# A change to a kernel

A Trainium2 kernel in raw Bass. Each change is traced through the code before it is run; then its result is given, and at the end why.

## The inputs

From the reference program:

~~~python
kernel_name = 'mk_adaln_d1_jaxref_r8_2db6c0'
_drawn_inputs = setup_inputs
def setup_inputs(seed: int=0):
    np.random.seed(seed)
    _w = jnp.asarray
    def _L0_attn_setup():
        import jax, jax.numpy as jnp
        import numpy as np
        BH = 32
        BW = 32
        key = jax.random.key(seed)
        k1, k2, k3, k4 = jax.random.split(key, 4)
        B, S, K, N = (2, 256, 512, 512)
        data = jax.random.normal(k1, (B, S, K), dtype=jnp.float32)
        weight = jax.random.normal(k2, (N, K), dtype=jnp.float32) * 0.02
        bias = jax.random.normal(k3, (N,), dtype=jnp.float32) * 0.02
        Nb, Kb = (N // BH, K // BW)
        block_on = jax.random.uniform(k4, (Nb, Kb)) < 0.3
        mask = jnp.repeat(jnp.repeat(block_on, BH, axis=0), BW, axis=1).astype(jnp.int32)
        return {'data': data, 'mask': mask, 'weight': weight, 'bias': bias}
    _L0_attn_in = _L0_attn_setup()
    def _L0_ffn_setup():
        import jax, jax.numpy as jnp
        import numpy as np
        DIM = 512
        HID = 1376
        R = 16
        SCALING = 32.0 / 16.0
        def _lora_linear(x, w, a, b):
            base = jnp.einsum('bsd,od->bso', x, w)
            low = jnp.einsum('bsr,or->bso', jnp.einsum('bsd,rd->bsr', x, a), b)
            return base + low * SCALING
        key = jax.random.key(seed)
        ks = jax.random.split(key, 10)
        s_in = 1.0 / np.sqrt(DIM)
        s_hid = 1.0 / np.sqrt(HID)
        return {'x': jax.random.normal(ks[0], (4, 256, DIM), jnp.float32), 'w1': jax.random.normal(ks[1], (HID, DIM), jnp.float32) * s_in, 'w3': jax.random.normal(ks[2], (HID, DIM), jnp.float32) * s_in, 'w2': jax.random.normal(ks[3], (DIM, HID), jnp.float32) * s_hid, 'lora_A1': jax.random.normal(ks[4], (R, DIM), jnp.float32) * s_in, 'lora_B1': jax.random.normal(ks[5], (HID, R), jnp.float32) * 0.02, 'lora_A3': jax.random.normal(ks[6], (R, DIM), jnp.float32) * s_in, 'lora_B3': jax.random.normal(ks[7], (HID, R), jnp.float32) * 0.02, 'lora_A2': jax.random.normal(ks[8], (R, HID), jnp.float32) * s_hid, 'lora_B2': jax.random.normal(ks[9], (DIM, R), jnp.float32) * 0.02}
    _L0_ffn_in = _L0_ffn_setup()
    _L0_c = _w((lambda *s: np.random.randn(*s).astype(np.float32) * 0.05)(2, 512))
    _L0_wmod = _w((lambda *s: np.random.randn(*s).astype(np.float32) * 0.05)(512, 6 * 512) * 512 ** (-0.5))
    _d = {'L0_attn_data': _L0_attn_in['data'], 'L0_attn_mask': _L0_attn_in['mask'], 'L0_attn_weight': _L0_attn_in['weight'], 'L0_attn_bias': _L0_attn_in['bias'], 'L0_ffn_w1': _L0_ffn_in['w1'], 'L0_ffn_w3': _L0_ffn_in['w3'], 'L0_ffn_w2': _L0_ffn_in['w2'], 'L0_ffn_lora_A1': _L0_ffn_in['lora_A1'], 'L0_ffn_lora_B1': _L0_ffn_in['lora_B1'], 'L0_ffn_lora_A3': _L0_ffn_in['lora_A3'], 'L0_ffn_lora_B3': _L0_ffn_in['lora_B3'], 'L0_ffn_lora_A2': _L0_ffn_in['lora_A2'], 'L0_ffn_lora_B2': _L0_ffn_in['lora_B2'], 'L0_c': _L0_c, 'L0_wmod': _L0_wmod}
    _x0 = _d['L0_attn_data']
    _d['L0_attn_data'] = jax.random.normal(jax.random.fold_in(jax.random.key(seed), 1), (2, 512, 512), dtype=_x0.dtype)
    del _x0
    return _d
def setup_inputs(seed=0):
    import zlib
    import numpy as np
    out = dict(_drawn_inputs(seed))
    spreads = {}
    factors = {'L0_attn_bias': 8.0}
    for name, (base, spread) in spreads.items():
        noise = np.random.default_rng([zlib.crc32(name.encode()), seed]).standard_normal(out[name].shape)
        drawn = base * np.exp(spread * noise) if base else spread * noise
        out[name] = jnp.asarray(drawn.astype(out[name].dtype))
    for name, factor in factors.items():
        out[name] = (out[name] * factor).astype(out[name].dtype)
    return out
~~~

## The kernel

This version passes the check below. Parts that the changes do not touch are left out, as marked.

~~~python
from contextlib import ExitStack
import numpy as np
import concourse.bass as bass
from concourse import mybir
P = 128
ALU = mybir.AluOpType
ACT = mybir.ActivationFunctionType
AX = mybir.AxisListType
F32 = mybir.dt.float32
F32R = mybir.dt.float32r
I32 = mybir.dt.int32
B, S, D, HID, R = 2, 512, 512, 1376, 16
BLOCK = 32
SCALING = 32.0 / 16.0
EPS = 1e-05
GATE_MIN = 0.25
KT = D // P
T = S // P
TILES = B * T
NORMS = 2 * TILES
HT = -(-HID // P)
WIDTH = [min(P, HID - j * P) for j in range(HT)]
NB = D // BLOCK
HALF = D // 2
SLOTS = 4
EARLY_TILES = 2
WARM_MATMULS = 26
RANKS = 4 * R
QUAD = 32
SHIFT_A, SCALE_A, GATE_A, SHIFT_F, SCALE_F, GATE_F = range(6)
# ... lines 31 to 34 left out
LORA_COLS = LORA_A2 + A2_COLS
LORA_EARLY = 3
LORA_CUTS = [(LORA_B13, LORA_B13 + 2 * P), (LORA_A13, LORA_A2 + P), (LORA_B2, LORA_B13),
             (LORA_B13 + 2 * P, LORA_A13), (LORA_A2 + P, LORA_COLS)]
LORA_A = (1, 4)
LORA_RAW = sum(hi - lo for lo, hi in LORA_CUTS[0:LORA_EARLY])
BLOCK_ONES, KEEP_B, KEEP_A = 0, P, P + 1
HALF_ON = P + 2
IDENT = P + 4
MOD_C = IDENT + P
CONST_COLS = MOD_C + B * KT
PASSES = [(0, 0), (1, 0), (0, 1), (1, 1)]
CHUNKS = 12
LOW_DVE = (8, 9, 10, 11)
X1_POOL = (0, 1, 2, 4, 5, 6, 7)
X2_POOL = (0, 1, 2, T, T + 2)
STEP_TURN = {3: 0, 4: 1, 5: 2, 6: 3}
MERGES = [("merge", r) for r in range(3 * HT)]
FIRST_MERGES = 2
FILL_TURN, FILL_COLS, FILL_H = 3, 3, 2
def side_jobs():
    jobs = [MERGES[2]]
    for s in range(HT):
        jobs += MERGES[3 * (s + 1):3 * (s + 2)]
        if s in STEP_TURN:
            jobs.append(("turn", STEP_TURN[s]))
    return jobs
SIDE_JOBS = side_jobs()
SIDE = {job: n for n, job in enumerate(SIDE_JOBS)}
def build(nc, x, mask, weight, bias, ffn, lora, wmod, consts, out):
# ... lines 65 to 67 left out
    with ExitStack() as ctx:
        def sb(name, shape, dt=F32, at=ctx):
            return at.enter_context(nc.sbuf_tensor(name, shape, dt))
        def sem(name):
            return ctx.enter_context(nc.semaphore(name))
# ... lines 73 to 84 left out
        shift = sb("shift", [P, 2, KT, B])
        one_plus = sb("one_plus", [P, 2, KT, B])
# ... lines 87 to 92 left out
        def weight_tiles(js, at):
            for j in js:
                up_hi.append(sb(f"w13_hi{j}", [P, KT, 2, WIDTH[j]], F32R, at))
                up_lo.append(sb(f"w13_lo{j}", [P, KT, 2, WIDTH[j]], F32R, at))
                down_hi.append(sb(f"w2_hi{j}", [P, D], F32R, at))
                down_lo.append(sb(f"w2_lo{j}", [P, D], F32R, at))
# ... lines 99 to 115 left out
            hbuf = sb("hbuf", [P, 2, S], at=early)
# ... lines 117 to 122 left out
        acc = [ctx.enter_context(nc.psum_tensor(f"acc{t}", [P, D], F32)) for t in range(T)]
        up_a = ctx.enter_context(nc.psum_tensor("up_a", [P, S], F32))
        up_b = ctx.enter_context(nc.psum_tensor("up_b", [P, S], F32))
        side = [ctx.enter_context(nc.psum_tensor(f"side{n}", [P, 512], F32)) for n in range(2)]
# ... lines 127 to 132 left out
        wmod_ga_loaded = sem("wmod_ga_loaded")
# ... lines 134 to 156 left out
        cols_ready = sem("cols_ready")
# ... lines 158 to 162 left out
        gate_row_ready = sem("gate_row_ready")
        gate_row_loaded = [sem(f"gate_row_loaded{b}") for b in range(B)]
        stats_ready = sem("stats_ready")
        moments_ready = sem("moments_ready")
        exponent_ready = sem("exponent_ready")
        variance_ready = sem("variance_ready")
        rstd_ready = sem("rstd_ready")
        centre_ready = sem("centre_ready")
        normed = sem("normed")
        normed_by_act = sem("normed_by_act")
        turned = sem("turned")
        h_ready = sem("h_ready")
        high_ready = sem("high_ready")
        low_by_pool = sem("low_by_pool")
        low_by_dve = sem("low_by_dve")
        attn_out = sem("attn_out")
        attn_gated = sem("attn_gated")
        x1_by_pool = sem("x1_by_pool")
        x1_by_dve = sem("x1_by_dve")
        b13_ready = sem("b13_ready")
        merge_out = sem("merge_out")
        merged = sem("merged")
        w_high_ready = sem("w_high_ready")
        w_ready = sem("w_ready")
        h1_out = sem("h1_out")
        silu_ready = sem("silu_ready")
        h3_out = sem("h3_out")
        g_ready = sem("g_ready")
# ... lines 191 to 197 left out
        def f32(ap):
            return ap.bitcast(F32)
        def weight_parts(r):
            j, n = divmod(r, 3)
            if n < 2:
                half = slice(n * KT // 2, (n + 1) * KT // 2)
                src = raw[:, r % SLOTS, 0:KT * WIDTH[j]].rearrange("p (k m n) -> p k m n", k=KT // 2, m=2)
                return src, up_hi[j][:, half], up_lo[j][:, half]
            return raw[0:WIDTH[j], r % SLOTS], down_hi[j][0:WIDTH[j]], down_lo[j][0:WIDTH[j]]
        def lora_place(n):
            start = sum(hi - lo for lo, hi in LORA_CUTS[n // LORA_EARLY * LORA_EARLY:n])
            return lora_raw[:, start:start + LORA_CUTS[n][1] - LORA_CUTS[n][0]]
        front = [up_a, up_b, *side]
        def turn_bank(q):
            i, k = divmod(q, KT)
            return (acc[k], (acc[1], acc[0], acc[2], acc[3])[k], (up_b, up_a, *side)[k])[i]
        def attn_bank(b, t):
            return acc[t] if b else front[t]
        def mask_bank(k):
            return acc[0] if k else side[0]
        def mod_bank(second):
            return up_a if second else up_b
        def merge_bank(r):
            return side[r] if r < FIRST_MERGES else side[SIDE[("merge", r)] % 2]
        def low_done(q):
            by_dve = sum(n in LOW_DVE for n in range(q + 1))
            return (low_by_dve, by_dve) if q in LOW_DVE else (low_by_pool, q + 1 - by_dve)
        def x1_done(n):
            by_pool = sum(m in X1_POOL for m in range(n + 1))
            return (x1_by_pool, by_pool) if n in X1_POOL else (x1_by_dve, n + 1 - by_pool)
        def x2_done(n):
            by_pool = sum(m in X2_POOL for m in range(n + 1))
            return (x2_by_pool, by_pool) if n in X2_POOL else (x2_by_dve, n + 1 - by_pool)
        def gate_rows_out(n):
            return (acc[0][:, P:2 * P], front[1][:, 0:P])[n]
        block = ctx.enter_context(nc.Block())
        @block.sync
        def _(sp):
            def load_x(b):
                for t in range(T):
                    sp.dma_start(xt[:, b, t], x_rows[b, :, t]).then_inc(x_loaded[b][t], 16)
            def load_attention(k):
                sp.dma_start(mask_sb[:, k], mask[:, k]).then_inc(mask_loaded[k], 16)
                sp.dma_start(wa[:, k], weight[:, k]).then_inc(wa_loaded[k], 16)
            def load_lora(n):
                lo, hi = LORA_CUTS[n]
                if n == LORA_EARLY:
                    sp.wait_ge(parts_ready, LORA_EARLY)
                sp.dma_start(lora_place(n), lora[:, lo:hi]).then_inc(lora_loaded[n], 16)
            def load_mod(lo, hi, loaded, ks=slice(0, KT)):
                sp.dma_start(wmod_sb[:, ks, lo * D:hi * D], wmod_rows[:, ks, lo * D:hi * D]).then_inc(loaded, 16)
            load_x(0)
            load_mod(SHIFT_A, GATE_A, wmod_a_loaded[0], slice(0, KT // 2))
            sp.dma_start(mask_sb[:, 0], mask[:, 0]).then_inc(mask_loaded[0], 16)
            load_mod(SHIFT_A, GATE_A, wmod_a_loaded[1], slice(KT // 2, KT))
            sp.dma_start(wa[:, 0], weight[:, 0]).then_inc(wa_loaded[0], 16)
            for k in range(1, KT):
                load_attention(k)
            load_mod(GATE_A, SHIFT_F, wmod_ga_loaded)
            load_x(1)
            load_lora(0)
            load_lora(1)
            load_mod(SHIFT_F, GATE_F, wmod_f_loaded)
            for r in range(3 * HT):
                if r == 2:
                    load_mod(GATE_F, GATE_F + 1, wmod_gf_loaded)
                    load_lora(2)
                elif r == 4:
                    for n in range(LORA_EARLY, len(LORA_CUTS)):
                        load_lora(n)
                if r >= SLOTS:
                    sp.wait_ge(w_ready, r - SLOTS + 1)
                sp.dma_start(raw[:, r % SLOTS], ffn[r]).then_inc(raw_loaded[r % SLOTS], 16)
            for b in range(B):
                sp.wait_ge(*((down_gated, T) if b else (gates_ready, 2)))
                for q in range(KT):
                    row = q * QUAD + b
# ... lines 275 to 282 left out
        def _(pool):
# ... lines 284 to 287 left out
            def root(n, count):
                pool.wait_ge(moments_ready, n + count)
                at = slice(n, n + count)
                nc.gpsimd.tensor_scalar(rstd[:, at], moments[:, at, 1], EPS, None, ALU.add
                                        ).then_inc(variance_ready, count)
                pool.wait_ge(variance_ready, n + count)
                nc.gpsimd.tensor_tensor(rstd[:, at], rstd[:, at], exponent[:, 0:count], ALU.pow
                                        ).then_inc(rstd_ready, count)
            def low(q):
                i, k = divmod(q, KT)
                b, _ = PASSES[i]
                pool.wait_ge(high_ready, q + 1)
                if q < CHUNKS:
                    pool.wait_ge(h_ready, q + 1)
                    src, tile = hbuf[:, q % 2], (slice(None), k)
                else:
                    src = work[:, k].rearrange("p (k s) -> p k s", k=KT)
                    tile = (slice(None), slice(None), slice(k * P, (k + 1) * P))
                nc.gpsimd.tensor_tensor(ht_lo[b][tile], src, f32(ht_hi[b][tile]), ALU.subtract
                                        ).then_inc(low_by_pool, 1)
            def spread(j):
                w = WIDTH[j]
                pool.wait_ge(parts_ready, 1 if j < 2 else len(LORA_CUTS))
                pool.wait_ge(half_on_ready, 1)
                if j:
                    pool.wait_ge(merge_out, 3 * (j - 1) + 2)
                for n in range(2):
                    nc.gpsimd.tensor_scalar(b13[:, n, 0:w],
                                            f32(parts[:, LORA_B13 + j * P:LORA_B13 + j * P + w]),
                                            half_on[:, n:n + 1], None, ALU.mult).then_inc(b13_ready, 1)
            def add_x1(n):
                b, t = divmod(n, T)
                pool.wait_ge(attn_gated, n + 1)
                nc.gpsimd.tensor_tensor(xt[:, b, t], mid[n % T], xt[:, b, t], ALU.add).then_inc(x1_by_pool, 1)
            def add_x2(n):
                b, t = divmod(n, T)
                pool.wait_ge(down_gated, n + 1)
                nc.gpsimd.tensor_tensor(xt[:, b, t], work[:, t], xt[:, b, t], ALU.add).then_inc(x2_by_pool, 1)
            def masked_weight_low(k):
                pool.wait_ge(wa_high_ready, k + 1)
                nc.gpsimd.tensor_tensor(wa_lo[k][:], wa[:, k], f32(wa_hi[k][:]), ALU.subtract).then_inc(wa_ready, 1)
            pool.wait_ge(ones_ready, 1)
            pool.wait_ge(exponent_ready, 1)
            root(0, 2)
            root(2, 2)
            pool.wait_ge(rstd_ready, 2)
            pool.wait_ge(bias_high_ready, 2)
            nc.gpsimd.tensor_tensor(bias_parts[QUAD:QUAD + 1], bias_raw[QUAD:QUAD + 1],
                                    f32(bias_parts[QUAD:QUAD + 1]), ALU.subtract).then_inc(bias_ready, 1)
            pool.wait_ge(bias_ready, 1)
            masked_weight_low(0)
            low(0)
            masked_weight_low(1)
            low(1)
            masked_weight_low(2)
            low(2)
            root(T, 2)
            root(T + 2, 2)
            masked_weight_low(3)
            low(3)
            low(KT)
            low(KT + 1)
            low(KT + 2)
            low(KT + 3)
            add_x1(0)
            add_x1(1)
            add_x1(2)
            root(2 * T, 2)
            root(2 * T + 2, 2)
            spread(0)
            spread(1)
            for n in range(T, TILES):
                if n in X1_POOL:
                    add_x1(n)
            spread(2)
            spread(3)
            root(3 * T, 2)
            root(3 * T + 2, 2)
            spread(4)
            spread(5)
            low(12)
            spread(6)
            low(13)
            spread(7)
            low(14)
            spread(8)
# ... lines 374 to 380 left out
        def _(act):
            act.dma_start(const[:], consts).then_inc(const_loaded, 16)
            for row in range(2):
                act.dma_start(bias_raw[row * QUAD:row * QUAD + 1], bias[row:row + 1]).then_inc(bias_loaded, 16)
            act.wait_ge(const_loaded, 16)
            act.wait_ge(silu_c_cleared, 1)
            nc.scalar.activation(silu_c[:, :, 0:B], const[:, MOD_C:MOD_C + B * KT].rearrange("p (k b) -> p k b", b=B),
                                 ACT.Silu).then_inc(silu_c_ready, 1)
            def bias_high():
                act.wait_ge(bias_loaded, 32)
                act.wait_ge(bias_cleared, 1)
                for row in range(2):
                    at = slice(row * QUAD, row * QUAD + 1)
                    nc.scalar.activation(bias_parts[at], bias_raw[at], ACT.Copy).then_inc(bias_high_ready, 1)
            def mod_evacuate(second):
                act.wait_ge(mod_out, 1 + second)
                nc.scalar.activation(mod_rows[:, second], mod_bank(second)[:, 0:HALF], ACT.Copy
                                     ).then_inc(mod_rows_ready, 1)
            def norm(n):
                i, t = divmod(n, T)
                act.wait_ge(centre_ready, 2 * i + 2)
                if i:
                    act.wait_ge(turned, KT * i)
                nc.scalar.activation(work[:, t], xt[:, PASSES[i][0], t], ACT.Identity, bias=centre[:, n:n + 1],
                                     scale=rstd[:, n:n + 1]).then_inc(normed_by_act, 1)
            def columns_of(q):
                i, k = divmod(q, KT)
                b, second = PASSES[i]
                return shift[:, second, k, b:b + 1], one_plus[:, second, k, b:b + 1]
            def high(q):
                i, k = divmod(q, KT)
                b, second = PASSES[i]
                act.wait_ge(turned, q + 1)
                if second:
                    act.wait_ge(attn_out, T * (b + 1))
                act.wait_ge(cols_ready, 1 + second)
                bias_col, scale = columns_of(q)
                nc.scalar.activation(ht_hi[b][:, k], turn_bank(q)[:], ACT.Identity, bias=bias_col, scale=scale
                                     ).then_inc(high_ready, 1)
            def whole(q):
                act.wait_ge(high_ready, q + 1)
                if q >= 2:
                    act.wait_ge(*low_done(q - 2))
                bias_col, scale = columns_of(q)
                nc.scalar.activation(hbuf[:, q % 2], turn_bank(q)[:], ACT.Identity, bias=bias_col, scale=scale
                                     ).then_inc(h_ready, 1)
            def modulate_tile(t):
                b, second = PASSES[3]
                act.wait_ge(turned, CHUNKS + t + 1)
                act.wait_ge(cols_ready, 2)
                src = side[SIDE[("turn", t)] % 2]
                for k in range(KT):
                    last = nc.scalar.activation(
                        work[:, t, k * P:(k + 1) * P], src[:, k * P:(k + 1) * P], ACT.Identity,
                        bias=shift[:, second, k, b:b + 1], scale=one_plus[:, second, k, b:b + 1])
                last.then_inc(h_ready, 1)
                act.wait_ge(h_ready, CHUNKS + t + 1)
                act.wait_ge(attn_out, TILES)
                nc.scalar.activation(ht_hi[b][:, :, t * P:(t + 1) * P], work[:, t].rearrange("p (k s) -> p k s", k=KT),
                                     ACT.Copy).then_inc(high_ready, 1)
            def weight_high(r):
                act.wait_ge(merged, r + 1)
                src, dst, _ = weight_parts(r)
                nc.scalar.activation(dst, src, ACT.Copy).then_inc(w_high_ready, 1)
            def gate_size(n):
                act.wait_ge(gate_out, n + 1)
                if n:
                    act.wait_ge(gates_ready, 1)
                nc.scalar.activation(gate_abs[:], gate_rows_out(n), ACT.Abs, scale=2.0
                                     ).then_inc(gate_abs_ready, 1)
            def gate_copy(b):
                act.wait_ge(spread_out, b + 1)
                act.wait_ge(block_on_ready, KT)
                nc.scalar.activation(gate_row_a[b], acc[2 + b][:], ACT.Copy).then_inc(gate_row_ready, 1)
            def lora_high(n):
                lo, hi = LORA_CUTS[n]
                act.wait_ge(lora_loaded[n], 16)
                nc.scalar.activation(parts[:, lo:hi], lora_place(n), ACT.Copy).then_inc(parts_high_ready, 1)
            def masked_weight_high(k):
                act.wait_ge(wa_masked, k + 1)
                nc.scalar.activation(wa_hi[k][:], wa[:, k], ACT.Copy).then_inc(wa_high_ready, 1)
            norm(2)
# ... lines 463 to 466 left out
            high(0)
            whole(0)
            masked_weight_high(1)
            high(1)
            whole(1)
            masked_weight_high(2)
            high(2)
            whole(2)
            masked_weight_high(3)
            high(3)
            whole(3)
            gate_size(0)
            norm(T + 2)
            norm(T + 3)
            gate_copy(0)
            gate_copy(1)
            high(4)
            whole(4)
            high(5)
            whole(5)
            high(6)
            whole(6)
            high(7)
            whole(7)
            lora_high(0)
            lora_high(1)
            lora_high(2)
            mod_evacuate(1)
            gate_size(1)
            norm(2 * T)
            norm(2 * T + 1)
            weight_high(0)
            weight_high(1)
            high(8)
            high(9)
            whole(8)
            high(10)
            high(11)
            whole(9)
            whole(10)
            whole(11)
            weight_high(2)
            for n in range(LORA_EARLY, len(LORA_CUTS)):
                lora_high(n)
            for s in range(B * HT):
                w = WIDTH[s % HT]
                more = s + 1 < HT
                act.wait_ge(h1_out, s + 1)
                if s:
                    act.wait_ge(g_low_ready, s)
                nc.scalar.activation(g[0:w], up_a[0:w], ACT.Silu).then_inc(silu_ready, 1)
                if more:
                    weight_high(3 * (s + 1))
                    weight_high(3 * (s + 1) + 1)
                act.wait_ge(g_ready, s + 1)
                nc.scalar.activation(g_hi[s % 2][0:w], g[0:w], ACT.Copy).then_inc(g_high_ready, 1)
                if more:
# ... lines 524 to 527 left out
        def _(dve):
            nc.vector.memset(f32(ht_lo[1][:, 0]), 1.0).then_inc(warm_ready, 1)
            def moment_place(n):
                return {2 * T + 2: 2 * T + 3, 2 * T + 3: 2 * T + 2}.get(n, n)
            def moment(n):
                i, t = divmod(n, T)
                b, second = PASSES[i]
                if second:
                    dve.wait_ge(*x1_done(T * b + t))
                else:
                    dve.wait_ge(x_loaded[b][t], 16)
                at = moment_place(n)
                if at >= 2:
                    dve.wait_ge(moments_ready, at - 1)
                nc.vector.bn_stats(stats[:, at % 2], xt[:, b, t]).then_inc(stats_ready, 1)
                dve.wait_ge(stats_ready, at + 1)
                nc.vector.bn_aggr(moments[:, n], stats[:, at % 2]).then_inc(moments_ready, 1)
            def norm(n):
                i, t = divmod(n, T)
                b, _ = PASSES[i]
                dve.wait_ge(rstd_ready, n + 1)
                if i:
                    dve.wait_ge(turned, KT * i)
                nc.vector.tensor_scalar(work[:, t], xt[:, b, t], moments[:, n, 0:1], rstd[:, n:n + 1],
                                        ALU.subtract, ALU.mult).then_inc(normed, 1)
            def centres(n):
                dve.wait_ge(rstd_ready, n + 2)
                at = slice(n, n + 2)
                nc.vector.scalar_tensor_tensor(centre[:, at], moments[:, at, 0], -1.0, rstd[:, at],
                                               ALU.mult, ALU.mult).then_inc(centre_ready, 2)
            def low(q):
                i, k = divmod(q, KT)
                b, _ = PASSES[i]
                dve.wait_ge(high_ready, q + 1)
                dve.wait_ge(h_ready, q + 1)
                nc.vector.tensor_tensor(ht_lo[b][:, k], hbuf[:, q % 2], f32(ht_hi[b][:, k]), ALU.subtract
                                        ).then_inc(low_by_dve, 1)
            def columns(second):
                dve.wait_ge(cols_out, 1 + second)
                src = up_a[:, second * HALF:(second + 1) * HALF].rearrange("p (c v h b) -> p v h c b", c=2, v=2, h=2)
                nc.vector.tensor_copy(shift[:, second].rearrange("p (h c) b -> p h c b", h=2), src[:, 0, :, :, 0:B])
                nc.vector.tensor_scalar(one_plus[:, second].rearrange("p (h c) b -> p h c b", h=2),
                                        src[:, 1, :, :, 0:B], 1.0, None, ALU.add).then_inc(cols_ready, 1)
            def mask_sum(k):
                dve.wait_ge(mask_loaded[k], 16)
                nc.vector.tensor_reduce(mask_part[:, k * NB:(k + 1) * NB],
                                        mask_sb[:, k].rearrange("p (n c) -> p n c", c=BLOCK),
                                        AX.X, ALU.add).then_inc(mask_summed, 1)
            def mask_weight(k):
                blocks = slice(k * NB, (k + 1) * NB)
                dve.wait_ge(mask_out, k + 1)
                nc.vector.tensor_scalar(block_on[:, blocks], mask_bank(k)[:, blocks], 0.0, None, ALU.is_gt
                                        ).then_inc(block_on_ready, 1)
                dve.wait_ge(block_on_ready, k + 1)
                dve.wait_ge(wa_loaded[k], 16)
                tile = wa[:, k].rearrange("p (n c) -> p n c", c=BLOCK)
                nc.vector.tensor_tensor(tile, tile, block_on[:, blocks].unsqueeze(2).broadcast_to([P, NB, BLOCK]),
                                        ALU.mult).then_inc(wa_masked, 1)
            def gates_of(n):
                dst = (gates_a, gates_f)[n]
                dve.wait_ge(gate_abs_ready, n + 1)
                nc.vector.tensor_scalar(dst[:], gate_rows_out(n), 0.0, -0.5, ALU.is_ge, ALU.add
                                        ).then_inc(gate_sign_ready, 1)
                dve.wait_ge(gate_sign_ready, n + 1)
                nc.vector.scalar_tensor_tensor(dst[:], gate_abs[:], 2 * GATE_MIN, dst[:], ALU.max, ALU.mult
                                               ).then_inc(gates_ready, 1)
            def lora_part(n):
                lo, hi = LORA_CUTS[n]
                keep = KEEP_A if n in LORA_A else KEEP_B
                dve.wait_ge(parts_high_ready, n + 1)
                nc.vector.scalar_tensor_tensor(parts[:, lo:hi], f32(parts[:, lo:hi]), const[:, keep:keep + 1],
                                               lora_place(n), ALU.mult, ALU.add).then_inc(parts_ready, 1)
            def attn_gate(n):
                b, t = divmod(n, T)
                dve.wait_ge(attn_out, n + 1)
                dve.wait_ge(gate_row_ready, b + 1)
                if b:
                    dve.wait_ge(*x1_done(n - T))
                nc.vector.tensor_tensor(mid[n % T], attn_bank(b, t)[:], gate_row_a[b], ALU.mult).then_inc(attn_gated, 1)
            def add_x1(n):
                b, t = divmod(n, T)
                dve.wait_ge(attn_gated, n + 1)
                nc.vector.tensor_tensor(xt[:, b, t], mid[n % T], xt[:, b, t], ALU.add).then_inc(x1_by_dve, 1)
            def merge(r):
                src, _, _ = weight_parts(r)
                rows = WIDTH[r // 3] if r % 3 == 2 else P
                cols = D if r % 3 == 2 else KT * WIDTH[r // 3]
                dve.wait_ge(raw_loaded[r % SLOTS], 16 * (r // SLOTS + 1))
                dve.wait_ge(merge_out, r + 1)
                w = raw[0:rows, r % SLOTS, 0:cols]
                nc.vector.scalar_tensor_tensor(w, merge_bank(r)[0:rows, 0:cols], SCALING, w,
                                               ALU.mult, ALU.add).then_inc(merged, 1)
            def weight_low(r):
                src, high, low_part = weight_parts(r)
                dve.wait_ge(w_high_ready, r + 1)
                nc.vector.tensor_tensor(low_part, src, f32(high), ALU.subtract).then_inc(w_ready, 1)
            def down_end(n):
                b, t = divmod(n, T)
                dve.wait_ge(down_out, n + 1)
                dve.wait_ge(gate_row_loaded[b], 16 * KT)
                if b:
                    dve.wait_ge(*x2_done(n - T))
                nc.vector.tensor_tensor(work[:, t], acc[t][:], gate_row[:], ALU.mult).then_inc(down_gated, 1)
                if n in X2_POOL:
                    return
                dve.wait_ge(down_gated, n + 1)
                nc.vector.tensor_tensor(xt[:, b, t], work[:, t], xt[:, b, t], ALU.add).then_inc(x2_by_dve, 1)
            moment(0)
            moment(1)
            moment(2)
            moment(3)
            dve.wait_ge(const_loaded, 16)
            nc.vector.tensor_copy(half_on[:], const[:, HALF_ON:HALF_ON + 2]).then_inc(half_on_ready, 1)
            norm(0)
            norm(1)
            centres(2)
            mask_sum(0)
            mask_weight(0)
            columns(0)
            mask_sum(1)
            mask_weight(1)
            mask_sum(2)
            mask_weight(2)
            mask_sum(3)
            mask_weight(3)
            gates_of(0)
            moment(4)
            moment(5)
            moment(6)
            moment(7)
            norm(T)
            norm(T + 1)
            centres(T + 2)
            lora_part(0)
            lora_part(1)
            for n in range(T):
                attn_gate(n)
            add_x1(3)
            moment(2 * T)
            moment(2 * T + 1)
            moment(2 * T + 3)
            moment(2 * T + 2)
            centres(2 * T)
            norm(2 * T + 2)
            norm(2 * T + 3)
            columns(1)
            gates_of(1)
            merge(0)
            merge(1)
            weight_low(0)
            weight_low(1)
            lora_part(2)
            for q in range(2 * KT, 3 * KT):
                low(q)
            merge(2)
            for n in range(T, 2 * T):
                attn_gate(n)
            for s in range(B * HT):
                w = WIDTH[s % HT]
                more = s + 1 < HT
                if s + 1 <= HT:
                    weight_low(3 * (s + 1) - 1)
                if more:
                    merge(3 * (s + 1))
                    merge(3 * (s + 1) + 1)
                    weight_low(3 * (s + 1))
                    weight_low(3 * (s + 1) + 1)
                dve.wait_ge(silu_ready, s + 1)
                dve.wait_ge(h3_out, s + 1)
                nc.vector.tensor_tensor(g[0:w], up_b[0:w], g[0:w], ALU.mult).then_inc(g_ready, 1)
                if more:
                    merge(3 * (s + 1) + 2)
# ... lines 700 to 710 left out
                    norm(n)
                    norm(n + 1)
                if s == HT:
                    for n in range(T):
                        down_end(n)
            for n in range(T, TILES):
                down_end(n)
        @block.tensor
        def _(pe):
            def free_side(job):
                n = SIDE[job]
                if n < 2:
                    pe.wait_ge(h_ready, CHUNKS - 1 + n)
                else:
                    kind, index = SIDE_JOBS[n - 2]
                    if kind == "turn":
                        pe.wait_ge(h_ready, CHUNKS + index + 1)
                    else:
                        pe.wait_ge(merged, index + 1)
                return side[n % 2]
            def turn(q):
                i, k = divmod(q, KT)
                pe.wait_ge(normed_by_act, 2 + 2 * i)
                pe.wait_ge(normed, 2 + 2 * i)
                if i == 1:
                    pe.wait_ge(h_ready, (2, 1, 3, 4)[k])
                    if k == 1:
                        pe.wait_ge(gates_ready, 1)
                    elif k > 1:
                        pe.wait_ge(gate_row_ready, k - 1)
                elif i == 2 and k < 2:
                    pe.wait_ge(attn_gated, T)
                    pe.wait_ge(cols_ready, 2)
                    pe.wait_ge(gates_ready, 2)
                elif i == 2:
                    pe.wait_ge(merged, k - 1)
                dst = turn_bank(q)
                for t in range(T):
                    last = nc.tensor.transpose(dst[:, t * P:(t + 1) * P], work[:, t, k * P:(k + 1) * P], ident)
                last.then_inc(turned, 1)
            def turn_tile(t):
                dst = free_side(("turn", t))
                pe.wait_ge(normed, 6 + t + 1)
                for k in range(KT):
                    last = nc.tensor.transpose(dst[:, k * P:(k + 1) * P], work[:, t, k * P:(k + 1) * P], ident)
                last.then_inc(turned, 1)
            def fill(count):
                for _ in range(count):
                    nc.tensor.matmul(side[1][:], ht_lo[1][:, 0, 0:P], ht_lo[1][:, 0], start=True, stop=True)
            def mod_rows_part(second, ks):
                for k in ks:
                    if second:
# ... lines 763 to 770 left out
                if KT - 1 in ks:
                    last.then_inc(mod_out, 1)
            def columns(second):
                pe.wait_ge(mod_rows_ready, 1 + second)
                for c in range(2):
                    at = second * HALF + c * P
                    last = nc.tensor.transpose(up_a[:, at:at + P], mod_rows[:, second, c * P:(c + 1) * P], ident)
                last.then_inc(cols_out, 1)
            def gate_rows(n):
# ... lines 780 to 783 left out
                else:
                    pe.wait_ge(wmod_ga_loaded, 16)
                    pe.wait_ge(block_on_ready, KT)
                for k in range(KT):
# ... lines 788 to 792 left out
            def gate_spread(b):
                pe.wait_ge(gates_ready, 1)
                pe.wait_ge(h_ready, 3 + b)
                for q in range(KT):
                    row = q * QUAD + b
                    last = nc.tensor.matmul(acc[2 + b][:, q * P:(q + 1) * P], ident[:, row:row + 1].broadcast_to([P, P]),
                                            gates_a[:], start=True, stop=True)
                last.then_inc(spread_out, 1)
            def mask_blocks(k):
                blocks = slice(k * NB, (k + 1) * NB)
                pe.wait_ge(mask_summed, k + 1)
                if k:
                    pe.wait_ge(block_on_ready, k)
                    pe.wait_ge(h_ready, 1)
                nc.tensor.matmul(mask_bank(k)[:, blocks], const[:, BLOCK_ONES:BLOCK_ONES + P], mask_part[:, blocks],
                                 start=True, stop=True).then_inc(mask_out, 1)
            def attend_bias(b):
                if b:
                    pe.wait_ge(gate_row_ready, B)
                    pe.wait_ge(h_ready, 2 * KT)
                for t in range(T):
                    nc.tensor.matmul(attn_bank(b, t)[:], ones[:], bias_parts[:], start=True, stop=False)
            def attend(b, k, m):
                if m == 0:
                    pe.wait_ge(high_ready, KT * b + k + 1)
                    if b == 0:
                        pe.wait_ge(wa_high_ready, k + 1)
# ... lines 820 to 822 left out
                else:
                    pe.wait_ge(*low_done(KT * b + k))
                h, w = ((ht_hi, wa_hi), (ht_hi, wa_lo), (ht_lo, wa_hi))[m]
                for t in range(T):
                    nc.tensor.matmul(attn_bank(b, t)[:], h[b][:, k, t * P:(t + 1) * P], w[k][:], start=False, stop=False)
            def attend_last(b):
                k = KT - 1
                pe.wait_ge(high_ready, KT * (b + 1))
                if b == 0:
                    pe.wait_ge(wa_ready, KT)
                pe.wait_ge(*low_done(KT * b + k))
                for t in range(T):
                    tile = slice(t * P, (t + 1) * P)
# ... lines 836 to 840 left out
            def merge(r):
                j, n = divmod(r, 3)
                w = WIDTH[j]
                if r < FIRST_MERGES:
                    pe.wait_ge(attn_gated, T)
                else:
                    free_side(("merge", r))
                dst = merge_bank(r)
                if n < 2:
                    pe.wait_ge(b13_ready, 2 * (j + 1))
                    for k in range(KT // 2):
                        at = LORA_A13 + (n * KT // 2 + k) * P
                        last = nc.tensor.matmul(dst[:, k * 2 * w:(k + 1) * 2 * w], parts[:, at:at + P],
                                                b13[:, :, 0:w], start=True, stop=True)
                else:
                    at, b2 = LORA_A2 + (j // 2) * P, LORA_B2 + j % 2 * D
                    last = nc.tensor.matmul(dst[0:w], parts[:, at:at + w], parts[:, b2:b2 + D], start=True, stop=True)
                last.then_inc(merge_out, 1)
            def up(s, n, dst, signal):
                b, j = divmod(s, HT)
                w = WIDTH[j]
                pe.wait_ge(w_high_ready, 3 * j + 2)
                for m, (w_part, h) in enumerate([(up_hi, ht_hi), (up_lo, ht_hi), (up_hi, ht_lo)]):
                    if m == 1:
                        pe.wait_ge(w_ready, 3 * j + 2)
                    for k in range(KT):
                        if s == 0 and m == 0:
                            pe.wait_ge(high_ready, 2 * KT + k + 1)
                        elif s == 0 and m == 2:
                            pe.wait_ge(*low_done(2 * KT + k))
                        last = nc.tensor.matmul(dst[0:w], w_part[j][:, k, n], h[b][:, k],
                                                start=(m == 0 and k == 0), stop=(m == 2 and k == KT - 1))
                last.then_inc(signal, 1)
            def down(s, t):
# ... lines 875 to 878 left out
                if j == 0:
                    pe.wait_ge(*((down_gated, t + 1) if b else (attn_gated, T + t + 1)))
                hi, lo = (h[s % 2][0:w, t * P:(t + 1) * P] for h in (g_hi, g_lo))
                nc.tensor.matmul(acc[t][:], hi, down_hi[j][0:w], start=(j == 0), stop=False)
# ... lines 883 to 900 left out
            pe.wait_ge(bias_ready, 1)
            pe.wait_ge(cols_ready, 1)
            pe.wait_ge(block_on_ready, 1)
            attend_bias(0)
# ... lines 905 to 939 left out
            turn(8)
            turn(9)
            turn(10)
            turn(11)
            attend_last(1)
            pe.wait_ge(parts_ready, LORA_EARLY)
            merge(2)
            for s in range(B * HT):
                more = s + 1 < HT
                if s == HT:
                    pe.wait_ge(high_ready, CHUNKS + T)
                    pe.wait_ge(low_by_pool, CHUNKS + T - len(LOW_DVE))
                pe.wait_ge(*((silu_ready, s) if s else (h_ready, CHUNKS - 1)))
                up(s, 0, up_a, h1_out)
                if more and s != 1:
                    merge(3 * (s + 1))
                    merge(3 * (s + 1) + 1)
                pe.wait_ge(*((g_ready, s) if s else (h_ready, CHUNKS)))
                up(s, 1, up_b, h3_out)
                if s == 1:
                    pe.wait_ge(parts_ready, len(LORA_CUTS))
                    merge(3 * (s + 1))
                    merge(3 * (s + 1) + 1)
                for t in range(T):
                    if s:
                        down(s - 1, t)
                    if t == 1 and more:
                        merge(3 * (s + 1) + 2)
                if s in STEP_TURN:
                    turn_tile(STEP_TURN[s])
            for t in range(T):
                down(B * HT - 1, t)
def launch_inputs(x, mask, weight, bias, w1, w3, w2, a1, b1, a3, b3, a2, b2, c, wmod):
    def by_feature(m):
        return m.reshape(KT, P, -1).transpose(1, 0, 2)
    ffn = np.zeros((3 * HT, P, D), np.float32)
    for j, w in enumerate(WIDTH):
        both = np.stack([by_feature(up[j * P:j * P + w].T) for up in (w1, w3)], axis=2)
        ffn[3 * j:3 * j + 2, :, 0:KT * w] = both.reshape(P, 2, KT * w).transpose(1, 0, 2)
        ffn[3 * j + 2, 0:w] = w2[:, j * P:j * P + w].T
    def stack(rows):
        return np.tile(rows, (RANKS // R, 1))
# ... lines 982 to 999 left out
    return {
# ... lines 1001 to 1003 left out
        "bias": np.tile(bias, (2, 1)),
# ... lines 1005 to 1009 left out
def kernel(L0_attn_data, L0_attn_mask, L0_attn_weight, L0_attn_bias, L0_ffn_w1, L0_ffn_w3, L0_ffn_w2,
# ... lines 1011 to 1019 left out
    for name, a in launch_inputs(*(np.asarray(g) for g in given)).items():
        a = np.ascontiguousarray(a)
        arrays[f"in_{name}"] = a
        args[name] = nc.dram_tensor(f"in_{name}", a.shape, mybir.dt.from_np(a.dtype), kind="ExternalInput").ap()
    out = nc.dram_tensor("out", (B, S, D), F32, kind="ExternalOutput").ap()
# ... lines 1025 to 1027 left out
~~~

## The check

Each version is built for the chip and then run in the instruction-level simulator with its race detector on. The run must end, and the outputs must be finite and agree with the reference within bounds. A version can fail by a data race, a semaphore race, a deadlock, NaN or inf, wrong values, a read of memory that it has not written, or a refusal by the build. The simulator fills memory that was never written with NaN and refuses most reads of bytes that still belong to an earlier tile.

## Change 1, to the kernel above

~~~diff
--- before.py
+++ after.py
@@ -46,6 +46,7 @@
 PASSES = [(0, 0), (1, 0), (0, 1), (1, 1)]
 CHUNKS = 12
 LOW_DVE = (8, 9, 10, 11)
+WHOLE_DVE = (9, 11)
 X1_POOL = (0, 1, 2, 4, 5, 6, 7)
 X2_POOL = (0, 1, 2, T, T + 2)
 STEP_TURN = {3: 0, 4: 1, 5: 2, 6: 3}
@@ -172,6 +173,7 @@
         normed_by_act = sem("normed_by_act")
         turned = sem("turned")
         h_ready = sem("h_ready")
+        h_by_dve = sem("h_by_dve")
         high_ready = sem("high_ready")
         low_by_pool = sem("low_by_pool")
         low_by_dve = sem("low_by_dve")
@@ -222,6 +224,9 @@
         def low_done(q):
             by_dve = sum(n in LOW_DVE for n in range(q + 1))
             return (low_by_dve, by_dve) if q in LOW_DVE else (low_by_pool, q + 1 - by_dve)
+        def h_done(q):
+            by_dve = sum(n in WHOLE_DVE for n in range(q + 1))
+            return (h_by_dve, by_dve) if q in WHOLE_DVE else (h_ready, q + 1 - by_dve)
         def x1_done(n):
             by_pool = sum(m in X1_POOL for m in range(n + 1))
             return (x1_by_pool, by_pool) if n in X1_POOL else (x1_by_dve, n + 1 - by_pool)
@@ -253,9 +258,9 @@
             sp.dma_start(wa[:, 0], weight[:, 0]).then_inc(wa_loaded[0], 16)
             for k in range(1, KT):
                 load_attention(k)
-            load_mod(GATE_A, SHIFT_F, wmod_ga_loaded)
             load_x(1)
             load_lora(0)
+            load_mod(GATE_A, SHIFT_F, wmod_ga_loaded)
             load_lora(1)
             load_mod(SHIFT_F, GATE_F, wmod_f_loaded)
             for r in range(3 * HT):
@@ -298,7 +303,7 @@
                 b, _ = PASSES[i]
                 pool.wait_ge(high_ready, q + 1)
                 if q < CHUNKS:
-                    pool.wait_ge(h_ready, q + 1)
+                    pool.wait_ge(*h_done(q))
                     src, tile = hbuf[:, q % 2], (slice(None), k)
                 else:
                     src = work[:, k].rearrange("p (k s) -> p k s", k=KT)
@@ -345,6 +350,7 @@
             root(T + 2, 2)
             masked_weight_low(3)
             low(3)
+            spread(0)
             low(KT)
             low(KT + 1)
             low(KT + 2)
@@ -354,7 +360,6 @@
             add_x1(2)
             root(2 * T, 2)
             root(2 * T + 2, 2)
-            spread(0)
             spread(1)
             for n in range(T, TILES):
                 if n in X1_POOL:
@@ -434,7 +439,7 @@
                         work[:, t, k * P:(k + 1) * P], src[:, k * P:(k + 1) * P], ACT.Identity,
                         bias=shift[:, second, k, b:b + 1], scale=one_plus[:, second, k, b:b + 1])
                 last.then_inc(h_ready, 1)
-                act.wait_ge(h_ready, CHUNKS + t + 1)
+                act.wait_ge(*h_done(CHUNKS + t))
                 act.wait_ge(attn_out, TILES)
                 nc.scalar.activation(ht_hi[b][:, :, t * P:(t + 1) * P], work[:, t].rearrange("p (k s) -> p k s", k=KT),
                                      ACT.Copy).then_inc(high_ready, 1)
@@ -476,6 +481,8 @@
             high(3)
             whole(3)
             gate_size(0)
+            lora_high(0)
+            lora_high(1)
             norm(T + 2)
             norm(T + 3)
             gate_copy(0)
@@ -488,8 +495,6 @@
             whole(6)
             high(7)
             whole(7)
-            lora_high(0)
-            lora_high(1)
             lora_high(2)
             mod_evacuate(1)
             gate_size(1)
@@ -502,9 +507,7 @@
             whole(8)
             high(10)
             high(11)
-            whole(9)
             whole(10)
-            whole(11)
             weight_high(2)
             for n in range(LORA_EARLY, len(LORA_CUTS)):
                 lora_high(n)
@@ -559,9 +562,20 @@
                 i, k = divmod(q, KT)
                 b, _ = PASSES[i]
                 dve.wait_ge(high_ready, q + 1)
-                dve.wait_ge(h_ready, q + 1)
+                dve.wait_ge(*h_done(q))
                 nc.vector.tensor_tensor(ht_lo[b][:, k], hbuf[:, q % 2], f32(ht_hi[b][:, k]), ALU.subtract
                                         ).then_inc(low_by_dve, 1)
+            def whole(q):
+                i, k = divmod(q, KT)
+                b, second = PASSES[i]
+                dve.wait_ge(high_ready, q + 1)
+                dve.wait_ge(cols_ready, 1 + second)
+                if q - 2 in LOW_DVE:
+                    dve.wait_ge(*low_done(q - 2))
+                else:
+                    dve.wait_ge(low_by_pool, q - 1)
+                nc.vector.tensor_scalar(hbuf[:, q % 2], turn_bank(q)[:], one_plus[:, second, k, b:b + 1],
+                                        shift[:, second, k, b:b + 1], ALU.mult, ALU.add).then_inc(h_by_dve, 1)
             def columns(second):
                 dve.wait_ge(cols_out, 1 + second)
                 src = up_a[:, second * HALF:(second + 1) * HALF].rearrange("p (c v h b) -> p v h c b", c=2, v=2, h=2)
@@ -650,11 +664,11 @@
             mask_weight(2)
             mask_sum(3)
             mask_weight(3)
-            gates_of(0)
             moment(4)
             moment(5)
             moment(6)
             moment(7)
+            gates_of(0)
             norm(T)
             norm(T + 1)
             centres(T + 2)
@@ -677,11 +691,17 @@
             weight_low(0)
             weight_low(1)
             lora_part(2)
-            for q in range(2 * KT, 3 * KT):
-                low(q)
+            whole(9)
+            low(8)
+            low(9)
+            attn_gate(T)
+            whole(11)
+            low(10)
+            low(11)
+            attn_gate(T + 1)
+            attn_gate(T + 2)
             merge(2)
-            for n in range(T, 2 * T):
-                attn_gate(n)
+            attn_gate(T + 3)
             for s in range(B * HT):
                 w = WIDTH[s % HT]
                 more = s + 1 < HT
@@ -720,11 +740,11 @@
             def free_side(job):
                 n = SIDE[job]
                 if n < 2:
-                    pe.wait_ge(h_ready, CHUNKS - 1 + n)
+                    pe.wait_ge(*h_done(CHUNKS - 2 + n))
                 else:
                     kind, index = SIDE_JOBS[n - 2]
                     if kind == "turn":
-                        pe.wait_ge(h_ready, CHUNKS + index + 1)
+                        pe.wait_ge(*h_done(CHUNKS + index))
                     else:
                         pe.wait_ge(merged, index + 1)
                 return side[n % 2]
@@ -949,12 +969,12 @@
                 if s == HT:
                     pe.wait_ge(high_ready, CHUNKS + T)
                     pe.wait_ge(low_by_pool, CHUNKS + T - len(LOW_DVE))
-                pe.wait_ge(*((silu_ready, s) if s else (h_ready, CHUNKS - 1)))
+                pe.wait_ge(*((silu_ready, s) if s else h_done(2 * KT + 1)))
                 up(s, 0, up_a, h1_out)
                 if more and s != 1:
                     merge(3 * (s + 1))
                     merge(3 * (s + 1) + 1)
-                pe.wait_ge(*((g_ready, s) if s else (h_ready, CHUNKS)))
+                pe.wait_ge(*((g_ready, s) if s else h_done(2 * KT)))
                 up(s, 1, up_b, h3_out)
                 if s == 1:
                     pe.wait_ge(parts_ready, len(LORA_CUTS))
~~~

### Trace

1. The diff, hunk by hunk.
- `WHOLE_DVE = (9, 11)` and semaphore `h_by_dve` are new, with helper `h_done(q)`.
- SP: `load_mod(GATE_A, SHIFT_F, wmod_ga_loaded)` moves behind `load_x(1)` and `load_lora(0)`; it touches `xt`, `lora_raw`, `wmod_sb`.
- Pool: `low(q)` waits on `h_done(q)`; `spread(0)` (writes `b13`) moves before `low(KT)`.
- ACT: the `modulate_tile` wait changes; `lora_high(0)`, `lora_high(1)` (`parts`) move up behind `gate_size(0)`; `whole(9)`, `whole(11)` are removed.
- DVE: `low` waits on `h_done`; a new `whole(q)` writes `hbuf[:, q % 2]` from `turn_bank(q)`; `gates_of(0)` moves behind `moment(7)`; `whole`, `low`, `attn_gate` and `merge(2)` are interleaved.
- PE: `free_side` and the two first `up` waits use `h_done`.

2. Values of `h_done`. For q = 0..8: (`h_ready`, q+1). q = 9: (`h_by_dve`, 1). q = 10: (`h_ready`, 10). q = 11: (`h_by_dve`, 2). q = 12+t: (`h_ready`, 11+t). ACT increments `h_ready` in `whole(0)`..`whole(8)` (9 times), `whole(10)` (the 10th), then `modulate_tile(0..3)` (11th to 14th). Each count names its own producer. The unchanged printed `h_ready` waits are (2,1,3,4) in `turn`, 3+b in `gate_spread`, 1 in `mask_blocks` and 2*KT = 8 in `attend_bias`; all are below 9, where nothing was renumbered.

3. Is `hbuf` overwritten too soon? `hbuf[:, 1]` holds `whole(7)` by ACT, read by Pool `low(7)`. DVE `whole(9)`: q-2 = 7 is not in `LOW_DVE`, so `dve.wait_ge(low_by_pool, q - 1)` needs 8, which is `low(0)`..`low(7)`. `whole(11)`: q-2 = 9, `low_done(9)` gives (`low_by_dve`, 2), so `low(8)` and `low(9)` are done. `hbuf[:, 0]`: ACT `whole(8)` waits `low_by_pool` 7, `whole(10)` waits `low_by_dve` 1. Readers: `low(8)` waits `h_ready` 9, `low(9)` waits `h_by_dve` 1, `low(10)` waits `h_ready` 10, `low(11)` waits `h_by_dve` 2. The same-engine read after write on DVE, which the Trainium skill's VectorE page says program order alone does not make safe, carries that semaphore wait.

4. PSUM banks. `turn_bank(8..11)` is `up_b, up_a, side0, side1`. Could ACT and DVE meet in one bank, which the PSUM page calls a collision even for two reads? `whole(9)` reads `up_a` after `high_ready` 10, so ACT's `high(9)` has finished; until PE has refilled `up_a`, ACT then reads `up_b`, `side0`, `side1` only. `whole(11)` reads `side1` after `high_ready` 12; ACT's next read is `side0` in `whole(10)`. `high(10)` and `high(11)` touch `side0` and `side1`, while DVE is in `up_a`. No shared bank.
The PE write into `up_a` in `up(0, 0)` waits `h_done(9)` = `h_by_dve` 1, the DVE reader. `up_b` waits `h_ready` 9, which is `whole(8)`. `merge(2)` is `SIDE` 0 in `side0`: `h_done(10)` = `h_ready` 10. `merge(3)` is `SIDE` 1 in `side1`: `h_done(11)` = `h_by_dve` 2. All four banks have the right last reader behind the wait.

5. Operands of the new `tensor_scalar`. `hbuf[:, q % 2]` is [P, 512] F32 in SBUF; the bank is [P, 512] F32 in PSUM, one PSUM tensor input. `one_plus[:, 1, k, 0:1]` and `shift[:, 1, k, 0:1]` are two [P, 1] pointer scalars, both F32. `PASSES[2]` is (0, 1), so b = 0, second = 1. The value is x*one_plus + shift, the same formula as ACT's scale and bias. A rounding difference from separate mult and add is of the order of an fp32 ulp, and the low part is taken from this whole value. Both columns come from `columns(1)`, guarded by `cols_ready` 2. Its `tensor_copy` into `shift` has no increment of its own; does 2 cover it? The next DVE instruction raises the count, and two `gates_of` ops, two merges and more lie between it and `whole(9)`, several of them with completion waits; ACT reads the same columns behind the same count.

6. Does the interleaved DVE order stall? `whole(9)` needs `high(9)` on ACT, behind `weight_high(0)` and `weight_high(1)`, which need `merged` 2; both merges precede on DVE. `low(8)` needs ACT `whole(8)`. `attn_gate(T)` needs `attn_out` 5 from `attend_last(1)`. Does that need `whole(11)`? PE issues `turn(8)`..`turn(11)` first; `turn(10)` needs `merged` 1, `turn(11)` needs `merged` 2, `normed` 6 comes from `norm(10)`, `norm(11)` already issued, and `attend_last(1)` needs `high_ready` 8 and `low_by_pool` 8. None of these is `whole(11)`. (Part of `attend_last` is left out.)
`whole(11)` then needs `high(11)`, and `low(10)` needs `whole(10)`, which needs `low(8)`. `attn_gate(T+1)` and `attn_gate(T+2)` need `attn_out` 6 and 7. `merge(2)` needs PE `merge(2)`: `parts_ready` 3 from `lora_part(2)`, earlier on DVE, and `h_ready` 10. `weight_high(2)` follows `merged` 3. `attn_gate(T+3)` needs `attn_out` 8. The chain advances.

7. `spread(0)` on Pool now precedes `low(4)`. It waits `parts_ready` 1 from DVE `lora_part(0)`, which follows `gates_of(0)`, `norm(4)`, `norm(5)`, `centres(6)`. Could those need a later Pool instruction? `centres(6)` needs `rstd_ready` 8, from `root(T, 2)` and `root(T + 2, 2)`, both before `low(3)`. `norm(4)` needs `turned` 4. `parts_high_ready` 1 comes from ACT `lora_high(0)`, behind `gate_size(0)` and `whole(3)`; `whole(3)` needs `low(1)`, earlier on Pool. `lora_high(1)` needs a DMA that has no wait in front of it. ACT `norm(T + 2)` needs `centre_ready` 4, also free of `spread(0)`. No cycle. `b13` is next written by `spread(1)`, which waits `merge_out` 2.

8. `gates_of(0)` after `moment(4)`..`moment(7)`: these need only `x_loaded[1][t]` and earlier moments. `acc[0]` is overwritten by `turn(5)`, which waits `gates_ready` 1, and `gate_size(1)` also waits it. The order of `lora_part` 0, 1, 2 matches the `lora_high` order, so `parts_high_ready` keeps its meaning. The moved loads on SP all lie ahead of its first wait, so their completion semaphores serve any order; `load_lora(0)` had no wait before either.

9. Earlier `attn_gate(T..T+2)`: `mid[n % T]` is rewritten after `x1_done(n - T)`, still waited inside the function. `acc[t]` waits `attn_out` n+1. `down` of batch 0 waits `attn_gated` T+t+1, with an unchanged order of n. Where `mid`, `b13`, `parts` and the tiles that reuse `early` lie in SBUF is left out; `hbuf` is last read by `low(11)`, still before `merge(2)` on DVE, and later ACT weight writes from `weight_high(2)` on wait `merged` 3 or more.

10. Forecast: a pass. The riskiest new access is DVE `whole(9)` reading `up_a` and writing `hbuf[:, 1]`; `dve.wait_ge(high_ready, q + 1)`, `dve.wait_ge(low_by_pool, q - 1)` and PE's `h_done(2 * KT + 1)` close it on all sides. The remaining doubt lies in left-out lines that might hold another count of `h_ready` or an alias.

Verdict before the run: it passes the check (chance of passing: 88 in 100).

### Result

The version passed the check. It also gave the right result on a Trainium2 chip.

## Why change 1 passed

A near version failed with a data race:

~~~text
PsumBankConflict: PSUM bank conflict (core 0): Activation READ(up_a) and the earlier DVE READ(up_a) both use PSUM bank 4, partitions 0-31, and nothing orders them: the earlier instruction is DVE instruction #68 and engine Activation is only synchronized with DVE instructions through #64.
[cut]
~~~

From that version to this one:

~~~diff
--- before.py
+++ after.py
@@ -504,9 +504,9 @@
             weight_high(1)
             high(8)
+            high(9)
             whole(8)
-            high(9)
             high(10)
+            high(11)
             whole(10)
-            high(11)
             weight_high(2)
             for n in range(LORA_EARLY, len(LORA_CUTS)):
@@ -569,5 +569,5 @@
                 i, k = divmod(q, KT)
                 b, second = PASSES[i]
-                dve.wait_ge(turned, q + 1)
+                dve.wait_ge(high_ready, q + 1)
                 dve.wait_ge(cols_ready, 1 + second)
                 if q - 2 in LOW_DVE:
@@ -695,10 +695,10 @@
             low(8)
             low(9)
+            attn_gate(T)
             whole(11)
-            attn_gate(T)
+            low(10)
+            low(11)
             attn_gate(T + 1)
-            low(10)
             attn_gate(T + 2)
-            low(11)
             merge(2)
             attn_gate(T + 3)
~~~

The most fragile place is the new DVE `whole(q)`. It reads `turn_bank(q)`, the same PSUM bank that ACT's `high(q)` reads: `up_a` for q = 9, `side[1]` for q = 11. The added `dve.wait_ge(high_ready, q + 1)` holds DVE until ACT's read has completed, and ACT no longer issues `whole(9)` or `whole(11)`. After `high(9)`, ACT reads `up_b` and the two side banks, and `up_a` only after PE has refilled it.

The near version had `dve.wait_ge(turned, q + 1)` there. That shows only that PE has filled the bank, so `high(9)` and `whole(9)` could read `up_a` together. The message names those two reads and says nothing orders them; likely DVE #68 is `whole(9)` and the Activation read is `high(9)`. The rule is in the message, and the Trainium skill's PSUM page agrees: two engines on one bank and quadrant collide, read against read included.

On the far side, PE's first `up` waits `h_done(2 * KT + 1)`, which is `h_by_dve` 1, before it writes `up_a`. `hbuf[:, 1]` is guarded by `low_by_pool` 8 and then `low_by_dve` 2. That the moved `high(9)` and `low(10)` matter to correctness is not run; the changed wait alone orders the pair.

The trace in hindsight. The forecast was right. Step 4 decided it: it asked whether ACT and DVE could read one bank together, and closed `up_a` with `high_ready` 10 and `side1` with `high_ready` 12, exactly what the near version lacked. Recounted: `h_ready` reaches 10 after `whole(10)` and 14 after `modulate_tile(3)`; `normed` is 6 after `norm(11)`. Step 6 on `attend_last` and step 9 on the SBUF that reuses `early` rested partly on left-out lines; the run shows no fault there, and the chip result was right.

To carry over. When one of two reads of a PSUM bank and quadrant moves to another engine, check that one of the two reads is ordered behind completion of the other, because a wait on the bank's producer alone leaves the two reads free to collide.
